# A change to a kernel

A Trainium2 kernel in raw Bass. Each change is traced through the code before it is run; then its result is given, and at the end why.

## The inputs

From the reference program:

~~~python
kernel_name = 'mk_xattn_ffn_d1_seqx_r8_465f9f'
~~~

The reference program's inputs, by name, type and shape:

~~~text
x: float32 [32, 64, 512]
ctx_4096: float32 [32, 64, 512]
L0_xattn_Wq: float32 [512, 4096]
L0_xattn_bq: float32 [4096]
L0_xattn_Wkv: float32 [512, 2048]
L0_xattn_bkv: float32 [2048]
L0_xattn_Wo: float32 [4096, 512]
L0_xattn_bo: float32 [512]
L0_ffn_router_w: float32 [8, 512]
L0_ffn_router_b: float32 [8]
L0_ffn_A: float32 [8, 16, 512]
L0_ffn_Bm: float32 [8, 512, 16]
~~~

## The kernel

This version passes the check below. Parts that the changes do not touch are left out, as marked.

~~~python
from contextlib import ExitStack
from itertools import count
import concourse.bass as bass
import concourse.mybir as mybir
F32 = mybir.dt.float32
F32R = mybir.dt.float32r
ACT = mybir.ActivationFunctionType
ALU = mybir.AluOpType
AX = mybir.AxisListType.X
P = 128
B, L, D = 32, 64, 512
NH, NKV, HD = 32, 8, 128
G = NH // NKV
KC = D // P
# ... lines 15 to 19 left out
DUOS = UNITS // 2
ND = NU // 2
UB = UTOK // L
PAIRS = UB // 2
QR = 32
# ... lines 25 to 27 left out
CHUNKS = 2 * NKV // KVH // 2
PARTS = 2
PTILES = TILES // PARTS
STEPS = PARTS * CHUNKS
E, R = 8, 16
ER = E * R
FN = ER + E
ETILES = 8
EBATCHES = TILES // ETILES
ATT_SCALE = 1.0 / float(HD) ** 0.5
LN_EPS = 1e-5
LORA_SCALE = 8.0 / R
SKIP = -3.0e38
# ... lines 41 to 47 left out
PROD_AT = {name: n for n, name in enumerate(PROD)}
OP_OF = {1: 0, 2: 1, 6: 2, 7: 3, 5: 4, 4: 5, 3: 6}
USE_OF = {op: n for n, op in enumerate(OP_OF[k] for k in (1, 6, 2, 7, 4, 5, 3))}
BUF_OF = {0: 0, 1: 1, 2: 2, 3: 3, 5: 0, 4: 2, 6: 1}
SUMS = [("y", 0), ("y", 1), ("c11", 0), ("c11", 1), ("z", 0), ("z", 1), ("c21", 0), ("c21", 1), ("w", 0), ("c22", 0),
        ("w", 1), ("c22", 1), ("c12", 0), ("c12", 1)]
SUM_AT = {name: n + 1 for n, name in enumerate(SUMS)}
HIGHS = [("c11", 0), ("c11", 1), ("c21", 0), ("c21", 1), ("c22", 0), ("c12", 0), ("c12", 1), ("c22", 1)]
HIGH_AT = {name: n + 1 for n, name in enumerate(HIGHS)}
LOWS = [("c11", 0), ("c11", 1), ("c21", 0), ("c21", 1), ("c22", 0), ("c12", 0), ("c22", 1), ("c12", 1)]
LOW_AT = {name: n + 1 for n, name in enumerate(LOWS)}
FIRST_HIGHS = [("c11", 0), ("c11", 1), ("c21", 0), ("c21", 1), ("c22", 0), ("c12", 0), ("c22", 1), ("c12", 1)]
FIRST_HIGH_AT = {name: n + 1 for n, name in enumerate(FIRST_HIGHS)}
FIRST_LOWS = [("c11", 0), ("c11", 1), ("c21", 0), ("c21", 1), ("c22", 0), ("c12", 0), ("c22", 1), ("c12", 1)]
FIRST_LOW_AT = {name: n + 1 for n, name in enumerate(FIRST_LOWS)}
PLACE = {"c11": (0, 0), "c12": (1, 0), "c21": (0, 2), "c22": (1, 2)}
COMBOS = {2: 2, 4: 1, 3: 3, 6: 4}
def parse(line):
    return [(w.rstrip("0123456789"), int(w.lstrip("abcdefghijklmnopqrstuvwxyzABCDEFGHIJKLMNOPQRSTUVWXYZ")))
            if w[-1].isdigit() else (w,) for w in line.split()]
TENSOR_TAIL = parse(
# ... lines 69 to 75 stand in the diff
    "f2 O2 peak3 n4 olow2 sum3 f3 n5 inv3 n6 Bm n7 f4 pturn3 st8 O3 O4 f5 st9 st10 st11 cb8 olow3 n8 f6 f7 O5 st12 "
    "st13 n9 n10 f8 R0 G0 O6 O7 st14 f9 H0 n11 st15 cb12 f10 f11 n12 n13 f12 f13 n14 n15 f14 f15 "
    "R1 G1 H1 e8 e10 e11 e13 e14 e15")
# ... lines 79 to 81 left out
def start_order():
# ... lines 83 to 85 left out
    for j in range(STEPS):
        part, chunk = j // CHUNKS, j % CHUNKS
        for t in range(PTILES):
            order.append(("V", j, t))
# ... lines 90 to 97 left out
            if j == STEPS - 1:
                order.append(("x", early[t]))
        for b in range(PTILES // 4):
            for k in range(KVH):
                order.append(("K", j, b, k))
                if j == 0 and b == 1:
                    order.append(("x", late[k]))
                if b == 1 and chunk == CHUNKS - 1 and part + 1 < PARTS:
# ... lines 106 to 121 stand in the diff
    with ctx:
        def sb(name, shape, dt=F32):
            return ctx.enter_context(nc.sbuf_tensor(name, shape, dt))
# ... lines 125 to 137 left out
        rb_bc = sb("rb_bc", [P, E])
        rev = sb("rev", [P, E])
# ... lines 140 to 146 left out
        a_rows, bm_rows, router_rows = raw[:, 0, :], raw[:, 1, :], raw[0:E, 2, :]
# ... lines 148 to 154 left out
        (fw_h, bm_h), (fw_l, bm_l) = (
            (m[:, 0:KC * FN].rearrange("p (c n) -> p c n", c=KC), m[:, KC * FN:KC * FN + D])
# ... lines 157 to 161 left out
        parts = sb("parts", [P, 7, D])
        bv_bc = parts[:, SLOTS:SLOTS + 2, :].rearrange("p t d -> p (t d)")
        x_copy = parts[:, 5, :].rearrange("p (c n) -> p c n", c=KC)
        bo_bc = v_raw.rearrange("p n d -> p (n d)")
# ... lines 166 to 175 stand in the diff
        xn = low_or_x.rearrange("p (t d) -> p t d", d=D)
        xn_tail = (k_raw.rearrange("p b l -> p (b l)"), raw[:, KC - 1, :])
        row_max, row_sum, other = (sb(name, [P, 2 * D // QR]) for name in ("row_max", "row_sum", "other"))
        stats = sb("stats", [P, TILES, 6])
        mean, apart = sb("mean", [P, TILES]), sb("apart", [P, 4])
        rstd = sb("rstd", [P, TILES])
# ... lines 182 to 187 stand in the diff
        bias_loaded, small_loaded, bc_loaded = sem("bias_loaded"), sem("small_loaded"), sem("bc_loaded")
        ident_cleared, ident_ready, const_ready = sem("ident_cleared"), sem("ident_ready"), sem("const_ready")
        w_loaded, wo_loaded, k_loaded, v_loaded = sem("w_loaded"), sem("wo_loaded"), sem("k_loaded"), sem("v_loaded")
# ... lines 191 to 193 left out
        kv_stored = {t: sem(f"kv_stored{t}") for t in (0, 1, 2, 3, 4, 6)}
# ... lines 195 to 206 left out
        gate_exp, hw_high = sem("gate_exp"), sem("hw_high")
# ... lines 208 to 213 left out
        ln_step, xn_ready, router_step, hw_ready = sem("ln_step"), sem("xn_ready"), sem("router_step"), sem("hw_ready")
        bias_ready, gate_diff, var_ready = sem("bias_ready"), sem("gate_diff"), sem("var_ready")
# ... lines 216 to 251 left out
        kv_value, kv_free, stored = [], [], {}
        for m, name in enumerate(kv_order):
            kv_free.append(stored.get(kv_slot[m], 0))
            stored[kv_slot[m]] = kv_free[m] + (32 if name[0] == "V" else 16)
            kv_value.append(stored[kv_slot[m]])
# ... lines 257 to 285 left out
            return g_bias[:, PLACE[c][1] + r:PLACE[c][1] + r + 1]
        def w_block(row, col):
# ... lines 288 to 295 stand in the diff
            return (DUO_TASKS * p + PROD_AT[k, r]) % RING
        def out_slot(p, j):
            return (DUO_TASKS * p + len(PROD) + j) % RING
        def high_at(d, c, r):
            return (FIRST_HIGH_AT if isinstance(d, int) and d == 0 else HIGH_AT)[c, r]
        def low_at(d, c, r):
# ... lines 302 to 308 stand in the diff
            return (w_block(0, 0), w_block(0, 1), s2, s3, s1, w_block(1, 1), s4)[op]
        EXPERT_BANKS = ((2, 3, 6), (7, 4, 2))
        def expert_place(t):
            batch, i = t // ETILES, t % ETILES
            return EXPERT_BANKS[batch][i // 3], i % 3
        def expert_banks(batch):
            return [(bank, slice(3 * n, min(3 * n + 3, ETILES))) for n, bank in enumerate(EXPERT_BANKS[batch])]
        block = ctx.enter_context(nc.Block())
        @block.sync
        def _(sp):
# ... lines 319 to 330 left out
            def store_kv(name):
# ... lines 332 to 334 left out
                if name[0] == "V":
                    for i in range(2):
                        sp.dma_start(values_v[:, chunk * KVH:(chunk + 1) * KVH, 2 * (part * PTILES + name[2]) + i, :],
                                     parts[i * L:(i + 1) * L, kv_slot[m], :].rearrange("p (g d) -> p g d", d=HD)
                                     ).then_inc(kv_stored[kv_slot[m]], 16)
                else:
                    r0, c0 = (chunk * KVH + name[3]) * HD, (part * (PTILES // 4) + name[2]) * UTOK
                    sp.dma_start(keys_dram[r0:r0 + HD, c0:c0 + UTOK], parts[:, kv_slot[m], :]).then_inc(kv_stored[kv_slot[m]], 16)
# ... lines 343 to 346 left out
            def values_at(g, T, i):
                rows = values_dram[bass.ds(g * L, L), T * UB * HD:(T + 1) * UB * HD]
# ... lines 349 to 371 left out
            sp.dma_start(bo_bc, bo.rearrange("(a d) -> a d", a=1).broadcast_to([P, D])).then_inc(bc_loaded, 16)
            sp.dma_start(rb_bc[:], router_b.rearrange("(a d) -> a d", a=1).broadcast_to([P, E])).then_inc(bc_loaded, 16)
            for name in START:
                if name[0] in "KV":
# ... lines 376 to 381 left out
                    if name == ("K", STEPS - 1, 0, 0):
                        m = kv_no["K", 0, 0, 0]
                        sp.wait_ge(kv_stored[kv_slot[m]], kv_value[m])
# ... lines 385 to 405 left out
            def opening():
# ... lines 407 to 420 left out
                for t in kv_stored:
                    sp.wait_ge(kv_stored[t], stored[t])
# ... lines 423 to 431 left out
            def duo(g, p):
                d = g * DUOS + p
                last_group = isinstance(g, int) and g == NKV - 1
                last = last_group and p == DUOS - 1
# ... lines 436 to 444 left out
                if p == 1 and last_group:
                    sp.wait_ge(wo_low, (STEPS + g) * KC + KC)
# ... lines 447 to 476 left out
        def _(pool):
# ... lines 478 to 482 left out
            for e in range(E):
                last = nc.gpsimd.memset(rev[:, e:e + 1], float(E - e))
            last.then_inc(const_ready, 1)
# ... lines 486 to 492 left out
            def split_wo(step, chunks):
                for c in chunks:
                    pool.wait_ge(wo_high, step * KC + c + 1)
                    low(wo_l[:, c, :], raw[:, c, :], wo_h[:, c, :]).then_inc(wo_low, 1)
# ... lines 497 to 500 left out
            def query_low(d, c, r):
                pool.wait_ge(q_high, d * 8 + high_at(d, c, r))
                low(q_place(qT_l, c, r), slot_of(c, r).rearrange("p (b l) -> p b l", l=L),
                    q_place(qT_h, c, r)).then_inc(q_low, 1)
            def shift(u, c):
                blocks = slice(c * D // QR, (c + 1) * D // QR)
                pool.wait_ge(peak_done, u * 2 + c + 1)
                nc.gpsimd.tensor_tensor(s[:, blocks, :], s[:, blocks, :],
                                        row_max[:, blocks].unsqueeze(2).broadcast_to([P, D // QR, QR]),
                                        ALU.subtract).then_inc(shifted, 1)
            def normalise(u, c):
                blocks = slice(c * D // QR, (c + 1) * D // QR)
                pool.wait_ge(inv_done, u * 2 + c + 1)
                nc.gpsimd.tensor_tensor(s[:, blocks, :], s[:, blocks, :],
                                        row_sum[:, blocks].unsqueeze(2).broadcast_to([P, D // QR, QR]),
                                        ALU.mult).then_inc(probs_ready, 1)
# ... lines 517 to 529 left out
            def differences(i):
                t = DUO_TILES[i][0]
                pool.wait_ge(diff_step, 2 * i + 2)
                nc.gpsimd.tensor_tensor(t_mem[:, 1], t_mem[:, 0], x_copy[:, 0:2, :], ALU.subtract)
                nc.gpsimd.tensor_tensor(t_mem[:, 3], x_copy[:, 2:4, :], t_mem[:, 0], ALU.subtract).then_inc(diff_ready, 1)
# ... lines 535 to 537 left out
            def residual(t):
                pool.wait_ge(xn_ready, norm_no["x", t] + 1)
                nc.gpsimd.tensor_tensor(y[:, t, :], y[:, t, :], bo_bc, ALU.add).then_inc(resid_ready, 1)
            def opening():
                residual(3)
                residual(7)
                keys_low(0)
                query_low(0, "c11", 0)
                query_low(0, "c11", 1)
# ... lines 547 to 556 stand in the diff
                keys_low(1)
                shift(0, 1)
                normalise(0, 0)
                probs_low(0, 0)
                split_wo(STEPS, [2])
                query_low(1, "c11", 0)
                normalise(0, 1)
                query_low(1, "c11", 1)
                probs_low(0, 1)
                split_wo(STEPS, [3])
                shift(1, 0)
                keys_low(2)
                query_low(1, "c21", 0)
                query_low(1, "c21", 1)
# ... lines 571 to 574 left out
                query_low(1, "c22", 0)
                normalise(1, 1)
                query_low(1, "c12", 0)
                probs_low(1, 1)
                query_low(1, "c22", 1)
                query_low(1, "c12", 1)
# ... lines 581 to 596 left out
            def duo(g, p):
# ... lines 598 to 604 left out
                query_low(d, "c11", 0)
                if p == 1:
                    split_wo(STEPS + g, [2])
                normalise(2 * d - 1, 0)
                if p == 1:
                    split_wo(STEPS + g, [3])
                query_low(d, "c11", 1)
                query_low(d, "c21", 0)
                values_low(2 * d - 1)
                query_low(d, "c21", 1)
# ... lines 615 to 617 left out
                query_low(d, "c22", 0)
                query_low(d, "c12", 0)
                query_low(d, "c22", 1)
                shift(2 * d, 0)
                query_low(d, "c12", 1)
# ... lines 623 to 634 left out
                    split_q(g + 1, [3], False)
                if p == 1 and last_group:
                    root("f", 0)
# ... lines 638 to 645 stand in the diff
            differences(1)
            pool.wait_ge(bc_loaded, 32)
            for t in (8, 12, 9, 13):
                residual(t)
            split_wo(1, range(KC))
# ... lines 651 to 655 left out
            split_wo(2, range(KC))
# ... lines 657 to 662 left out
            split_wo(3, range(KC))
# ... lines 664 to 686 left out
            for t in COPIED:
                m = copy_no["e", t]
                pool.wait_ge(tile_copied, m + 1)
                nc.gpsimd.tensor_tensor(y[:, t, :], parts[:, 3 + m % COPY_SLOTS, :], y[:, t, :], ALU.add).then_inc(tile_added, 1)
        @block.scalar
        def _(act):
# ... lines 693 to 703 left out
            def split_wo(step, chunks):
                act.wait_ge(wo_loaded, step * 16 + 16)
                for c in chunks:
                    high(wo_h[:, c, :], raw[:, c, :]).then_inc(wo_high, 1)
            def split_q(g, ops, first):
                for op in ops:
                    if op in COMBOS:
                        act.wait_ge(combined, g * 4 + COMBOS[op])
                    else:
                        act.wait_ge(w_loaded, (STEPS + g) * 16)
# ... lines 714 to 753 left out
            def values_high(u):
                act.wait_ge(v_loaded, u * 32 + 32)
                high(v_h[:], v_raw[:]).then_inc(v_high, 1)
# ... lines 757 to 762 left out
            def swap(dst, src, blocks):
                for q in (0, 2):
                    act.copy(dst[q * QR:(q + 1) * QR, blocks], src[(q + 1) * QR:(q + 2) * QR, blocks])
                    last = act.copy(dst[(q + 1) * QR:(q + 2) * QR, blocks], src[q * QR:(q + 1) * QR, blocks])
                return last
# ... lines 768 to 776 left out
                act.wait_ge(shifted, u * 2 + c + 1)
                nc.scalar.activation(s[:, blocks, :], s[:, blocks, :], ACT.Exp, scale=ATT_SCALE).then_inc(exp_done, 1)
            def swap_sum(u, c):
# ... lines 780 to 798 stand in the diff
                query_high(0, "c22", 1)
                copy_half(0, 1)
                swap_max(0, 0)
                query_high(0, "c12", 1)
# ... lines 803 to 808 left out
                split_wo(STEPS, [2])
                query_high(1, "c11", 0)
# ... lines 811 to 814 left out
                query_high(1, "c11", 1)
# ... lines 816 to 819 left out
                split_wo(STEPS, [3])
# ... lines 821 to 866 left out
            def duo(g, p):
                d = g * DUOS + p
                last_group = isinstance(g, int) and g == NKV - 1
                split, last = p == 1 and not last_group, p == 1 and last_group
# ... lines 871 to 929 left out
            for name in START:
# ... lines 931 to 935 left out
                elif name[0] == "V" and name[2] == (2 if name[1] % 2 else 4):
                    if name[1] > 0:
                        act.wait_ge(ring_filled, pos["K", name[1] - 1, 1, KVH - 1] + 1)
                    split_wo(name[1], range(KC))
                elif name[0] == "K":
                    step, i = name[1], name[2] * KVH + name[3]
                    if i == 0:
# ... lines 943 to 945 left out
                        else:
                            act.wait_ge(wo_low, STEPS * KC)
# ... lines 948 to 959 left out
            for name in SCALAR_TAIL:
                kind, n = name[0], pos.get(name)
# ... lines 962 to 971 left out
                elif kind == "vhigh":
                    values_high(NU - 1)
# ... lines 974 to 978 left out
                elif kind == "A":
                    act.wait_ge(ring_filled, n + 1)
                    high(fw_h[:, :, 0:ER], banks[:, tail_slot[name], :].rearrange("p (c n) -> p c n", c=KC)).then_inc(small_high, 1)
                elif kind == "router":
                    act.wait_ge(ring_filled, n + 1)
                    high(fw_h[:, :, ER:FN], banks[:, tail_slot[name], 0:KC * E].rearrange("p (c n) -> p c n", c=KC)).then_inc(small_high, 1)
                elif kind == "Bm":
                    act.wait_ge(ring_filled, n + 1)
                    high(bm_h, banks[:, tail_slot[name], :]).then_inc(small_high, 1)
                elif kind == "e":
                    m = copy_no[name]
                    if m >= COPY_SLOTS:
                        act.wait_ge(tile_added, m - COPY_SLOTS + 1)
                    act.wait_ge(ring_filled, n + 1)
# ... lines 993 to 998 stand in the diff
                        act.wait_ge(ring_filled, pos["H", name[1], c] + 1)
                        high(hwT_h[:, name[1], c * 512:(c + 1) * 512], banks[:, tail_slot["H", name[1], c], :]).then_inc(hw_high, 1)
        @block.vector
        def _(dve):
            def low(dst, src, high_part):
                return nc.vector.tensor_tensor(dst, src, high_part.bitcast(F32), ALU.subtract)
            def tile_low(name):
# ... lines 1006 to 1012 left out
                i = [n for n, two in enumerate(DUO_TILES) if t in two][0]
# ... lines 1014 to 1018 left out
                else:
                    if i > 0:
                        dve.wait_ge(diff_low, i)
                    nc.vector.tensor_tensor(t_mem[:, 2], src[:, 0:2, :], x_copy[:, 0:2, :], ALU.subtract).then_inc(diff_step, 1)
                    dve.wait_ge(diff_step, 2 * i + 1)
                    nc.vector.tensor_tensor(t_mem[:, 0], src[:, 2:4, :], t_mem[:, 2], ALU.subtract).then_inc(diff_step, 1)
                    low(xo[:, 6, 1, :, cols], src[:, 2:4, :], xo[:, 6, 0, :, cols]).then_inc(tile_emptied, 1)
            def keys_or_values(name):
# ... lines 1027 to 1029 left out
                if kv_free[m] > 0:
                    dve.wait_ge(kv_stored[kv_slot[m]], kv_free[m])
                dve.wait_ge(ring_filled, n + 1)
                chunk = name[1] % CHUNKS
                if name[0] == "V":
                    ins = nc.vector.tensor_tensor(parts[:, kv_slot[m], :], ring[:, start_slot(n), :],
# ... lines 1036 to 1041 left out
            def combine_w(g, what, first):
                s2, s1, s3, s4 = w_combos(first)
                if what == 1:
                    dve.wait_ge(w_loaded, (STEPS + g) * 16)
# ... lines 1046 to 1050 left out
                    ins = nc.vector.tensor_tensor(s1, w_block(1, 0), w_block(1, 1), ALU.add)
                elif what == 2:
                    dve.wait_ge(combined, 4 * g + 1)
                    ins = nc.vector.tensor_tensor(s2, s1, w_block(0, 0), ALU.subtract)
                elif what == 3:
                    ins = nc.vector.tensor_tensor(s3, w_block(0, 0), w_block(1, 0), ALU.subtract)
                else:
                    dve.wait_ge(combined, 4 * g + 2)
                    ins = nc.vector.tensor_tensor(s4, w_block(0, 1), s2, ALU.subtract)
# ... lines 1060 to 1070 left out
            def ln_combine(kind, t0):
# ... lines 1072 to 1075 left out
                nc.vector.tensor_tensor(mean[:, four], mean_e, mean_o, ALU.add).then_inc(ln_step, 1)
                nc.vector.tensor_tensor(apart[:], mean_e, mean_o, ALU.subtract).then_inc(ln_step, 1)
                nc.vector.tensor_tensor(rstd[:, four], sq_e, sq_o, ALU.add).then_inc(ln_step, 1)
                dve.wait_ge(ln_step, done + 7)
                nc.vector.tensor_scalar(mean[:, four], mean[:, four], 0.5, None, ALU.mult).then_inc(ln_step, 1)
                nc.vector.tensor_tensor(apart[:], apart[:], apart[:], ALU.mult).then_inc(ln_step, 1)
                nc.vector.tensor_scalar(rstd[:, four], rstd[:, four], 1.0 / D, LN_EPS, ALU.mult,
                                        ALU.add).then_inc(ln_step, 1)
                dve.wait_ge(ln_step, done + 10)
                nc.vector.scalar_tensor_tensor(out=rstd[:, four], in0=apart[:], scalar=0.25, in1=rstd[:, four],
                                               op0=ALU.mult, op1=ALU.add).then_inc(var_ready, 1)
            def ln_tile(kind, t):
# ... lines 1088 to 1092 left out
                if kind == "f" and t < 2:
                    dve.wait_ge((k_low, wo_low)[t], (NU, (STEPS + NKV) * KC)[t])
                nc.vector.tensor_scalar(xn_tail[n % 2] if kind == "f" else xn[:, n % 2, :], y[:, t, :],
                                        mean[:, t:t + 1], rstd[:, t:t + 1],
                                        ALU.subtract, ALU.mult).then_inc(xn_ready, 1)
# ... lines 1098 to 1105 left out
            def y_sum(d, p, r):
                dve.wait_ge(copied, d * 2 + r + 1)
                slot_free(d, "c12", r)
                nc.vector.tensor_tensor(slot_of("y", r), product_of(d, p, 6, r), slot_of("x", r), ALU.add).then_inc(summed, 1)
            def z_sum(g, d, p, r):
                slot_free(d, "c22", r)
                if p == 0 and r == 1:
                    dve.wait_ge(w_low, QLOWS + g * OPS + OPS)
                made(d, "y", r)
                nc.vector.tensor_tensor(slot_of("z", r), product_of(d, p, 7, r), slot_of("y", r), ALU.add).then_inc(summed, 1)
            def w_sum(d, p, r):
                made(d, "z", r)
                nc.vector.tensor_tensor(slot_of("w", r), product_of(d, p, 5, r), slot_of("y", r), ALU.add).then_inc(summed, 1)
            def query_sum(d, p, c, r):
# ... lines 1120 to 1122 left out
                elif c == "c21":
                    dve.wait_ge(q_low, d * 8 + low_at(d, "c11", 0))
                made(d, {"c11": "y", "c21": "z", "c22": "c21", "c12": "w"}[c], r)
                nc.vector.scalar_tensor_tensor(out=slot_of(c, r), in0=product_of(d, p, k, r), scalar=q_bias(c, r),
                                               in1=slot_of(what, r), op0=ALU.add, op1=ALU.add).then_inc(summed, 1)
            def s_add(u, c):
# ... lines 1129 to 1132 left out
                whole = sT[:, cols].rearrange("p (n q) -> p n q", n=2)
                nc.vector.tensor_tensor(whole[0:L], att_s[0:L, :, 0, :], half[L:P, c], ALU.add)
                nc.vector.tensor_tensor(whole[L:P], att_s[L:P, :, 1, :], half[0:L, c], ALU.add).then_inc(s_added, 1)
            def s_max(u, c):
# ... lines 1137 to 1140 left out
                nc.vector.tensor_reduce(row_max[:, blocks], s[:, blocks, :], AX, ALU.max).then_inc(max_done, 1)
# ... lines 1142 to 1146 left out
            def s_sum(u, c):
                blocks = slice(c * D // QR, (c + 1) * D // QR)
                dve.wait_ge(exp_done, u * 2 + c + 1)
                nc.vector.tensor_reduce(row_sum[:, blocks], s[:, blocks, :], AX, ALU.add).then_inc(sum_done, 1)
            def s_inverse(u, c):
                blocks = slice(c * D // QR, (c + 1) * D // QR)
                dve.wait_ge(sum_swapped, u * 2 + c + 1)
                nc.vector.tensor_tensor(row_sum[:, blocks], row_sum[:, blocks], other[:, blocks],
                                        ALU.add).then_inc(total_done, 1)
                dve.wait_ge(total_done, u * 2 + c + 1)
                nc.vector.reciprocal(row_sum[:, blocks], row_sum[:, blocks]).then_inc(inv_done, 1)
# ... lines 1158 to 1161 left out
            def add_out(u, T, i, slot):
                t = T * UT + i
                dve.wait_ge(out_filled, u * UT + i + 1)
                nc.vector.tensor_tensor(y[:, t, :], ring[:, slot, :], y[:, t, :], ALU.add).then_inc(y_added, 1)
# ... lines 1166 to 1168 left out
                    out_rows_of(oT_h, c, i)).then_inc(o_low, 1)
            def opening():
                nc.vector.tensor_copy(g_bias[:], bias[:, 0:G]).then_inc(bias_ready, 1)
# ... lines 1172 to 1185 stand in the diff
                query_sum(0, 0, "c22", 0)
                w_sum(0, 0, 1)
                query_sum(0, 0, "c22", 1)
                query_sum(0, 0, "c12", 0)
                s_add(0, 0)
                query_sum(0, 0, "c12", 1)
# ... lines 1192 to 1200 left out
                query_sum(1, 1, "c11", 0)
                query_sum(1, 1, "c11", 1)
                p_turn(0, 0)
                z_sum(0, 1, 1, 0)
                s_sum(0, 1)
                z_sum(0, 1, 1, 1)
# ... lines 1207 to 1217 left out
                query_sum(1, 1, "c22", 0)
# ... lines 1219 to 1264 left out
            def duo(g, p):
                d = g * DUOS + p
                last_group = isinstance(g, int) and g == NKV - 1
                split, last = p == 1 and not last_group, p == 1 and last_group
                def add(j):
# ... lines 1270 to 1315 left out
                add(3)
# ... lines 1317 to 1324 left out
                add(4)
                add(5)
                if last:
# ... lines 1328 to 1333 left out
                if not last:
                    add(6)
                    s_max(2 * d + 1, 0)
                    add(7)
                if not last:
                    s_add(2 * d + 1, 1)
            steps = count(1)
            def chain(ins):
                ins.then_inc(router_step, 1)
# ... lines 1343 to 1382 stand in the diff
                    dve.wait_ge(hw_high, batch * 2 + c + 1)
                    low(hwT_l[:, batch, c * 512:(c + 1) * 512], banks[:, tail_slot["H", batch, c], :],
                        hwT_h[:, batch, c * 512:(c + 1) * 512]).then_inc(ring_emptied, 1)
            dve.wait_ge(const_ready, 2)
            for name in start_vector_order(START):
                kind, n = name[0], pos.get(name)
# ... lines 1389 to 1398 left out
                elif kind == "S":
# ... lines 1400 to 1404 left out
                if name == ("K", STEPS - 1, 0, 2):
# ... lines 1406 to 1414 left out
            for name in VECTOR_TAIL:
                kind, n = name[0], pos.get(name)
                if kind == "O":
# ... lines 1418 to 1420 left out
                    nc.vector.tensor_tensor(y[:, t, :], banks[:, tail_slot[name], :], y[:, t, :], ALU.add).then_inc(y_added, 1)
                elif kind == "e":
                    dve.wait_ge(ring_filled, n + 1)
                    nc.vector.tensor_tensor(y[:, name[1], :], banks[:, tail_slot[name], :], y[:, name[1], :],
                                            ALU.add).then_inc(ring_emptied, 1)
# ... lines 1426 to 1450 left out
                elif kind == "A":
                    dve.wait_ge(small_high, n_small["A"])
                    low(fw_l[:, :, 0:ER], banks[:, tail_slot[name], :].rearrange("p (c n) -> p c n", c=KC), fw_h[:, :, 0:ER]).then_inc(ring_emptied, 1)
                elif kind == "router":
                    dve.wait_ge(small_high, n_small["router"])
                    low(fw_l[:, :, ER:FN], banks[:, tail_slot[name], 0:KC * E].rearrange("p (c n) -> p c n", c=KC), fw_h[:, :, ER:FN]).then_inc(ring_emptied, 1)
                elif kind == "Bm":
                    dve.wait_ge(small_high, n_small["Bm"])
                    low(bm_l, banks[:, tail_slot[name], :], bm_h).then_inc(ring_emptied, 1)
# ... lines 1460 to 1466 left out
        def _(pe):
# ... lines 1468 to 1487 left out
            def turn_columns(dst, src, width=P):
                rows = src.shape[0]
                for c in range(KC):
                    last = nc.tensor.transpose(dst[:, c * width:(c + 1) * width], src[:, c * P:(c + 1) * P],
# ... lines 1492 to 1506 left out
            def values(name):
                _, step, t = name
# ... lines 1509 to 1513 left out
                for c in range(KC):
# ... lines 1515 to 1518 left out
                    last = passes(ring[:, start_slot(n), :], (tokens_h[:, c], tokens_l[:, c]), (wv_h[:, c, :], wv_l[:, c, :]),
                                  c == 0, c == KC - 1)
                last.then_inc(ring_filled, 1)
            def keys(name):
                _, step, b, k = name
                n, cols = pos[name], slice(k * HD, (k + 1) * HD)
                wait_slot(n)
                for c in range(KC):
                    if b == 0 and k == 0:
                        pe.wait_ge(wo_low, step * KC + c + 1)
                    last = passes(ring[:, start_slot(n), :], (wo_h[:, c, cols], wo_l[:, c, cols]),
                                  (cT[b][0][:, c, :], cT[b][1][:, c, :]), c == 0, c == KC - 1)
                last.then_inc(ring_filled, 1)
# ... lines 1532 to 1534 left out
            def product(g, p, k, r):
# ... lines 1536 to 1543 left out
                before = {6: None, 1: None, 2: "x", 7: "y", 4: "c11", 5: "z", 3: "c21"}[k]
                if before == "x":
                    pe.wait_ge(copied, d * 2 + r + 1)
                elif before is not None:
                    pe.wait_ge(summed, d * len(SUMS) + SUM_AT[before, r])
                elif first:
                    pe.wait_ge(ring_emptied, FIRST_UNIT - RING + 1 + n)
                elif second:
                    pe.wait_ge(summed, SUM_AT["c22" if k == 1 else "c12", r])
                else:
                    pe.wait_ge(y_added, d * 8 - 16 + UT + n + 1)
                rows, slot = slice(r * HD, (r + 1) * HD), product_slot(p, k, r)
                for c in range(2):
                    last = passes(ring[:, slot, :], (w_h[:, op, c, rows], w_l[:, op, c, rows]),
                                  (xo[:, buf, 0, c, :], xo[:, buf, 1, c, :]), c == 0, c == 1)
                last.then_inc(prod_filled, 1)
            def out_project(u, slot, i):
                pe.wait_ge(o_low, u * 4 + 2 + i // 2 * 2)
                tok = slice(i * P, (i + 1) * P)
                for h in range(G):
                    last = passes(ring[:, slot, :], (oT_h[:, h, tok], oT_l[:, h, tok]),
                                  (wo_h[:, h, :], wo_l[:, h, :]), h == 0, h == G - 1)
                last.then_inc(out_filled, 1)
            def scores(d, k, c):
                u = 2 * d + k
                pe.wait_ge(q_low, d * 8 + max(low_at(d, name, r) for name in (("c12", "c22") if k else ("c11", "c21")) for r in range(2)))
# ... lines 1570 to 1572 left out
                for b in range(4 * c, 4 * c + 4):
# ... lines 1574 to 1576 left out
                    last = mm(dst, kT[:, b].rearrange("p i l -> p (i l)"), q_l, start=False, stop=True)
                    if b % 2:
                        last.then_inc(scores_filled, 1)
            def outputs(u, c):
# ... lines 1581 to 1590 left out
                for n in range(2 * c, 2 * c + 2):
                    for v, p in ((v_h, pT_h), (v_l, pT_h), (v_h, pT_l)):
                        for i in range(2):
                            keys_of = slice(i * L, (i + 1) * L)
                            last = mm(value_place(u, c, i)[:, n % 2 * G * L:(n % 2 + 1) * G * L], v[keys_of, n, :], p[keys_of, n, :],
                                      start=p is pT_h and v is v_h, stop=p is pT_l)
                            if n % 2 and p is pT_l:
                                last.then_inc(o_filled, 1)
            def out(d, p, j):
                if j < 4:
                    pe.wait_ge(summed, d * len(SUMS) + SUM_AT[("c22", "c12")[j // 2], j % 2])
# ... lines 1602 to 1604 left out
            def opening():
# ... lines 1606 to 1639 left out
                pe.wait_ge(wo_low, STEPS * KC + KC)
# ... lines 1641 to 1654 left out
            def duo(g, p):
# ... lines 1656 to 1671 left out
                if p == 1:
                    pe.wait_ge(wo_low, (STEPS + g) * KC + KC)
# ... lines 1674 to 1688 left out
            def down(t):
                batch = t // ETILES
                bank, place = expert_place(t)
                if t in (0, 3):
                    pe.wait_ge(o_low, (NU - 2) * UT + 2 + bank - 2 + 1)
# ... lines 1694 to 1703 left out
                for c in range(KC):
                    last = passes(expert_mem[:, bank, place, :], (f_h[:, c, :], f_l[:, c, :]),
                                  (fw_h[:, c, :], fw_l[:, c, :]), c == 0, c == KC - 1)
                last.then_inc(experts_filled, 1)
            def turn_products(batch):
                for c in range(2):
                    pe.wait_ge(hw_ready, batch * 3 + 2 + c)
                    name = ("H", batch, c)
                    wait_tail_slot(name)
                    for t in range(4 * c, 4 * c + 4):
                        last = nc.tensor.transpose(banks[:, tail_slot[name], (t % 4) * P:(t % 4 + 1) * P], hw[:, t, :], ident[:])
                    last.then_inc(ring_filled, 1)
            def up(name):
                batch, i = name[1] // ETILES, name[1] % ETILES
                pe.wait_ge(ring_emptied, emptied_at["H", batch, i // 4])
# ... lines 1719 to 1724 left out
            for name in START:
                kind, n = name[0], pos.get(name)
                if kind == "bias":
                    rows = NH + NKV
                    wait_slot(n)
                    pe.wait_ge(bias_loaded, 48)
                    nc.tensor.transpose(ring[:, start_slot(n), 0:rows], bias_rows, ident[0:rows, 0:rows]).then_inc(ring_filled, 1)
# ... lines 1732 to 1749 left out
            for name in TENSOR_TAIL:
# ... lines 1751 to 1756 left out
                elif kind == "A":
                    pe.wait_ge(small_loaded, 16 * (2 + KC))
                    wait_tail_slot(name)
                    turn_columns(banks[:, tail_slot[name], :], a_rows).then_inc(ring_filled, 1)
                elif kind == "router":
                    pe.wait_ge(small_loaded, 16 * (2 + KC))
                    wait_tail_slot(name)
                    turn_columns(banks[:, tail_slot[name], :], router_rows, E).then_inc(ring_filled, 1)
                elif kind == "Bm":
                    wait_tail_slot(name)
                    turn_columns(banks[:, tail_slot[name], :], bm_rows).then_inc(ring_filled, 1)
# ... lines 1768 to 1794 left out
~~~

## The check

Each version is built for the chip and then run in the instruction-level simulator with its race detector on. The run must end, and the outputs must be finite and agree with the reference within bounds. A version can fail by a data race, a semaphore race, a deadlock, NaN or inf, wrong values, a read of memory that it has not written, or a refusal by the build. The simulator fills memory that was never written with NaN and refuses most reads of bytes that still belong to an earlier tile.

## Change 1, to the kernel above

~~~diff
--- before.py
+++ after.py
@@ -69,7 +69,8 @@
     "PV0 A PV1 O0 f0 f1 router O1 O2 f2 D0 D1 f3 Bm PV2 D2 f4 O3 D3 f5 O4 D4 PV3 O5 f6 f7 D5 D6 f8 D7 f9 f10 O6 O7 "
     "H0 D8 D9 f11 D10 f12 D11 f13 D12 f14 D13 f15 D14 D15 e0 e1 e2 e3 e4 e5 H1 e6 e7 e8 e9 e10 e11 e12 e13 e14 e15")
 COPIED = (0, 1, 2, 3, 4, 5, 6, 7, 9, 12)
-LATE_BANKS = (0, 1, 3, 6)
+LATE_BANKS = (0, 1, 6)
+CHOICE_BANK = 3
 COPY_SLOTS = 4
 VECTOR_TAIL = parse(
     "y6 max2 y7 olow0 n0 n1 sadd3 A olow1 O0 peak2 st4 max3 router sum2 f0 n2 inv2 st5 O1 n3 f1 pturn2 st6 st7 cb4 "
@@ -106,16 +107,17 @@
                     order.append(("c", (part + 1) * PTILES + k))
     return order
 def start_vector_order(order):
-    after = {("V", 0, 3): [("S", 8)], ("V", 0, 5): [("S", 12)], ("V", 0, 6): [("n", 8), ("n", 12)],
+    after = {("V", 0, 7): [("S", 8)], ("K", 0, 0, 0): [("S", 12)], ("K", 0, 0, 2): [("n", 8), ("n", 12)],
              ("V", 1, 3): [("n", 10), ("n", 14)],
              ("V", 2, 5): [("S", 0)], ("K", 2, 0, 0): [("S", 4)], ("K", 2, 1, 3): [("n", 0), ("n", 4)]}
+    before = {}
     runs = ([8, 12, 9, 13], [10, 14, 11, 15], [0, 4, 1, 5, 2, 6, 3, 7])
     for run in runs:
         for a, b in zip(run, run[2:]):
-            after["x", a] = [("n", b)]
+            before["x", a] = [("n", b)]
     steps = []
     for name in order:
-        steps += [name] + after.get(name, [])
+        steps += before.get(name, []) + [name] + after.get(name, [])
     return steps
 def build(nc, x, ctx_in, wq, bq, wkv, bkv, wo, bo, router_w, router_b, A, Bm, out, keys_dram, values_dram):
     ctx = ExitStack()
@@ -166,10 +168,6 @@
         sT = sb("sT", [P, 2 * D])
         t_mem = sT.rearrange("p (o k n) -> p o k n", o=4, k=2)
         hw = parts[:, 0:2, :].rearrange("p t d -> p (t d)").rearrange("p (t n) -> p t n", n=ER)
-        lg, lg2, sel1, sel2, mark = (
-            parts[:, 2, i * ETILES * E:(i + 1) * ETILES * E].rearrange("p (t e) -> p t e", e=E) for i in range(5))
-        m1, m2, top, diff, gate1, gate2 = (
-            parts[:, 2, 5 * ETILES * E + i * ETILES:5 * ETILES * E + (i + 1) * ETILES] for i in range(6))
         low_or_x = sb("low_or_x", [P, 2 * D])
         half = low_or_x.rearrange("p (c n q) -> p c n q", c=2, q=G * L)
         s = low_or_x.rearrange("p (n l) -> p n l", l=QR)
@@ -182,6 +180,17 @@
         exponent = sb("exponent", [P, 4])
         hwT_h, hwT_l = (o.rearrange("p h n -> p (h n)").rearrange("p (k n) -> p k n", k=EBATCHES) for o in (oT_h, oT_l))
         banks = ctx.enter_context(nc.psum_tensor("banks", [P, RING + 4, 512], F32))
+        def choice(batch):
+            tiles, rows = ({}, {})
+            for n, name in enumerate(("lg", "lg2", "sel1", "sel2", "mark", "both1")):
+                shared = batch > 0 and name not in ("sel1",)
+                mem = banks[:, CHOICE_BANK, :] if shared else parts[:, 2, :]
+                tiles[name] = mem[:, n * ETILES * E:(n + 1) * ETILES * E].rearrange("p (t e) -> p t e", e=E)
+            for n, name in enumerate(("m1", "m2", "top", "diff", "whole", "gate1", "gate2")):
+                mem = banks[:, CHOICE_BANK, :] if batch > 0 and name in ("diff", "whole") else parts[:, 2, :]
+                rows[name] = mem[:, 7 * ETILES * E + n * ETILES:7 * ETILES * E + (n + 1) * ETILES]
+            both = parts[:, 2, 6 * ETILES * E:7 * ETILES * E].rearrange("p (t e) -> p t e", e=E)
+            return tiles, rows, both
         ring, att, turn = banks[:, 0:RING, :], banks[:, RING:RING + 2, :], banks[:, RING + 2:RING + 4, :]
         att_s = att.rearrange("p n (b q) -> p n b q", b=2)
         expert_mem = banks[:, :, 0:3 * FN].rearrange("p n (k f) -> p n k f", f=FN)
@@ -288,8 +297,9 @@
             return raw[:, 2 * col:2 * col + 2, row * HALF:(row + 1) * HALF]
         def slot_of(name, r):
             if name == "c21":
-                return parts[:, 6 if r == 0 else 0, :]
-            return parts[:, {"x": 0, "c11": 0, "y": 2, "w": 2, "c12": 2, "z": 4, "c22": 4}[name] + r, :]
+                return parts[:, 4 if r == 0 else 5, :]
+            return parts[:, {"x": (5, 6), "c11": (5, 6), "y": (2, 0), "w": (2, 0), "c12": (2, 0), "z": (1, 3),
+                             "c22": (1, 3)}[name][r], :]
         def start_slot(n):
             return (n - FIRST_UNIT) % RING
         def product_slot(p, k, r):
@@ -302,7 +312,7 @@
             return (FIRST_LOW_AT if isinstance(d, int) and d == 0 else LOW_AT)[c, r]
         def w_combos(first):
             memory = (low_or_x[:, 0:D], low_or_x[:, D:2 * D], sT[:, 0:D], sT[:, D:2 * D]) if first else (
-                parts[:, 3, :], parts[:, 6, :], parts[:, 4, :], parts[:, 5, :])
+                parts[:, 0, :], parts[:, 4, :], parts[:, 1, :], parts[:, 3, :])
             return [m.rearrange("p (k n) -> p k n", k=2) for m in memory]
         def w_source(op, first):
             s2, s1, s3, s4 = w_combos(first)
@@ -547,10 +557,10 @@
                 query_low(0, "c21", 0)
                 query_low(0, "c21", 1)
                 split_wo(STEPS, [0])
+                query_low(0, "c22", 0)
                 values_low(0)
-                query_low(0, "c22", 0)
+                query_low(0, "c12", 0)
                 split_wo(STEPS, [1])
-                query_low(0, "c12", 0)
                 query_low(0, "c22", 1)
                 shift(0, 0)
                 query_low(0, "c12", 1)
@@ -638,8 +648,8 @@
                 shift(2 * d + 1, 0)
                 if split:
                     split_q(g + 1, [5, 4, 6], False)
+            split_wo(0, range(KC))
             root("x", 8)
-            split_wo(0, range(KC))
             root("x", 12)
             split_wv(1)
             differences(0)
@@ -780,19 +790,18 @@
                 act.wait_ge(sum_done, u * 2 + c + 1)
                 swap(other, row_sum, slice(c * D // QR, (c + 1) * D // QR)).then_inc(sum_swapped, 1)
             def opening():
-                act.wait_ge(kv_stored[0], stored[0])
                 first_product(0, 0, 0)
-                act.wait_ge(kv_stored[1], stored[1])
+                act.wait_ge(kv_stored[6], stored[6])
                 first_product(0, 0, 1)
                 keys_high(0)
                 query_high(0, "c11", 0)
                 query_high(0, "c11", 1)
-                split_wo(STEPS, [0])
-                values_high(0)
                 query_high(0, "c21", 0)
                 query_high(0, "c21", 1)
+                split_wo(STEPS, [0])
                 query_high(0, "c22", 0)
                 copy_half(0, 0)
+                values_high(0)
                 split_wo(STEPS, [1])
                 query_high(0, "c12", 0)
                 first_product(1, 1, 0)
@@ -993,6 +1002,7 @@
                     act.copy(parts[:, 3 + m % COPY_SLOTS, :], banks[:, tail_slot[name], :]).then_inc(tile_copied, 1)
                 elif kind == "G":
                     act.wait_ge(gate_diff, name[1] + 1)
+                    diff = choice(name[1])[1]["diff"]
                     nc.scalar.activation(diff, diff, ACT.Exp).then_inc(gate_exp, 1)
                 else:
                     for c in range(2):
@@ -1172,14 +1182,15 @@
                 dve.wait_ge(bias_ready, 1)
                 dve.wait_ge(kv_stored[2], stored[2])
                 y_sum(0, 0, 0)
-                dve.wait_ge(kv_stored[3], stored[3])
+                dve.wait_ge(kv_stored[0], stored[0])
                 y_sum(0, 0, 1)
                 query_sum(0, 0, "c11", 0)
                 query_sum(0, 0, "c11", 1)
+                dve.wait_ge(kv_stored[1], stored[1])
+                z_sum(0, 0, 0, 0)
+                dve.wait_ge(kv_stored[3], stored[3])
+                z_sum(0, 0, 0, 1)
                 dve.wait_ge(kv_stored[4], stored[4])
-                z_sum(0, 0, 0, 0)
-                z_sum(0, 0, 0, 1)
-                dve.wait_ge(kv_stored[6], stored[6])
                 query_sum(0, 0, "c21", 0)
                 query_sum(0, 0, "c21", 1)
                 w_sum(0, 0, 0)
@@ -1343,40 +1354,45 @@
                 dve.wait_ge(router_step, next(steps))
             def over(v):
                 return v.unsqueeze(2).broadcast_to([P, ETILES, E])
-            def first_max(values, peak, sel):
-                chain(nc.vector.tensor_reduce(peak, values, AX, ALU.max))
-                if values is lg2:
-                    nc.vector.tensor_tensor(diff, m2, m1, ALU.subtract).then_inc(gate_diff, 1)
-                chain(nc.vector.tensor_tensor(mark, values, over(peak), ALU.is_ge))
+            def first_max(batch, values, peak, sel):
+                tiles, rows, _ = choice(batch)
+                mark, top = tiles["mark"], rows["top"]
+                chain(nc.vector.tensor_reduce(rows[peak], tiles[values], AX, ALU.max))
+                if peak == "m2":
+                    nc.vector.tensor_tensor(rows["diff"], rows["m2"], rows["m1"], ALU.subtract).then_inc(gate_diff, 1)
+                chain(nc.vector.tensor_tensor(mark, tiles[values], over(rows[peak]), ALU.is_ge))
                 chain(nc.vector.tensor_tensor(mark, mark, rev[:].unsqueeze(1).broadcast_to([P, ETILES, E]), ALU.mult))
                 chain(nc.vector.tensor_reduce(top, mark, AX, ALU.max))
-                chain(nc.vector.tensor_tensor(sel, mark, over(top), ALU.is_equal))
+                chain(nc.vector.tensor_tensor(tiles[sel], mark, over(top), ALU.is_equal))
             def router_choice(batch):
+                tiles = choice(batch)[0]
                 dve.wait_ge(experts_filled, (batch + 1) * ETILES)
                 for bank, ts in expert_banks(batch):
                     n = ts.stop - ts.start
-                    last = nc.vector.tensor_tensor(lg[:, ts, :], expert_mem[:, bank, 0:n, ER:FN],
+                    last = nc.vector.tensor_tensor(tiles["lg"][:, ts, :], expert_mem[:, bank, 0:n, ER:FN],
                                                    rb_bc[:].unsqueeze(1).broadcast_to([P, n, E]), ALU.add)
                 chain(last)
-                first_max(lg, m1, sel1)
-                chain(nc.vector.scalar_tensor_tensor(out=lg2, in0=sel1, scalar=SKIP, in1=lg, op0=ALU.mult, op1=ALU.add))
-                first_max(lg2, m2, sel2)
+                first_max(batch, "lg", "m1", "sel1")
+                chain(nc.vector.scalar_tensor_tensor(out=tiles["lg2"], in0=tiles["sel1"], scalar=SKIP, in1=tiles["lg"],
+                                                     op0=ALU.mult, op1=ALU.add))
+                first_max(batch, "lg2", "m2", "sel2")
             def router_gates(batch):
+                tiles, rows, both = choice(batch)
                 dve.wait_ge(gate_exp, batch + 1)
-                chain(nc.vector.tensor_scalar(top, diff, 1.0, 1.0 / LORA_SCALE, ALU.add, ALU.mult))
-                chain(nc.vector.reciprocal(gate1, top))
-                nc.vector.tensor_tensor(sel1, sel1, over(gate1), ALU.mult).then_inc(router_step, 1)
+                chain(nc.vector.tensor_scalar(rows["whole"], rows["diff"], 1.0, 1.0 / LORA_SCALE, ALU.add, ALU.mult))
+                chain(nc.vector.reciprocal(rows["gate1"], rows["whole"]))
+                nc.vector.tensor_tensor(tiles["both1"], tiles["sel1"], over(rows["gate1"]), ALU.mult).then_inc(router_step, 1)
                 next(steps)
-                chain(nc.vector.tensor_tensor(gate2, gate1, diff, ALU.mult))
-                chain(nc.vector.tensor_tensor(sel2, sel2, over(gate2), ALU.mult))
-                chain(nc.vector.tensor_tensor(sel1, sel1, sel2, ALU.add))
+                chain(nc.vector.tensor_tensor(rows["gate2"], rows["gate1"], rows["diff"], ALU.mult))
+                chain(nc.vector.tensor_tensor(both, tiles["sel2"], over(rows["gate2"]), ALU.mult))
+                chain(nc.vector.tensor_tensor(both, tiles["both1"], both, ALU.add))
                 if batch > 0:
                     dve.wait_ge(ring_filled, pos["H", batch - 1, 1] + 1)
                 for bank, ts in expert_banks(batch):
                     n = ts.stop - ts.start
                     nc.vector.tensor_tensor(hw[:, ts, :].rearrange("p t (e r) -> p t e r", e=E),
                                             expert_mem[:, bank, 0:n, 0:ER].rearrange("p t (e r) -> p t e r", e=E),
-                                            sel1[:, ts, :].unsqueeze(3).broadcast_to([P, n, E, R]),
+                                            both[:, ts, :].unsqueeze(3).broadcast_to([P, n, E, R]),
                                             ALU.mult).then_inc(hw_ready, 1)
             def hw_lows(batch):
                 for c in range(2):
~~~

### Trace

1. Hunks in order.
- `LATE_BANKS` drops bank 3; new `CHOICE_BANK = 3`.
- `start_vector_order`: S8, S12, n8, n12 move later; the `after["x", a]` entries become `before`.
- The SBUF names `lg … gate2` in `parts[:, 2, :]` go.
- `choice(batch)` is new: batch 1 puts lg, lg2, sel2, mark, both1, diff and whole in PSUM bank 3.
- `slot_of` and `w_combos` renumber the `parts` slots.
- Pool: `values_low(0)` after c22, c12 before split 1; `split_wo(0)` before `root("x", 8)`.
- ACT opening: waits on `kv_stored[6]` only; split 0 and `values_high(0)` move later.
- ACT `G` takes `diff` from `choice`.
- DVE opening: waits on `kv_stored` 2, 0, 1, 3, 4.
- Router functions use the `choice` dictionaries, with separate `both1`, `both`, `whole`.

2. Slot renumbering. Old to new is 0→5, 1→6, 2→2, 3→0, 4→1, 5→3, 6→4. x/c11 (0,1)→(5,6); y/w/c12 (2,3)→(2,0); z/c22 (4,5)→(1,3); c21 (6,0)→(4,5). `w_combos` 3,6,4,5→0,4,1,3. The map is one to one, so relations between query slots hold, for example c21 r=1 on c11 r=0's slot, guarded by `dve.wait_ge(q_low, d * 8 + low_at(d, "c11", 0))`.

3. Are the first writes guarded against the key and value stores? x r=1 in slot 6 follows `act.wait_ge(kv_stored[6], stored[6])`. y takes slots 2 and 0 after those waits; z takes 1 and 3 after theirs; c21 r=0 takes 4 after its own. Slot 5 has no store: `kv_stored` names 0, 1, 2, 3, 4, 6. That part closes.

4. Slot 5 also holds `x_copy`, and `bv_bc` starts at `SLOTS`, a constant left out. `first_product(0, 0, 0)` now writes slot 5 with no `kv_stored` wait before it. The `bv_bc` reads are DVE V additions; the first product on PE waits `ring_emptied`, which follows those units. For `x_copy`, the last pool `differences` read ends in `diff_ready`, whose waiter is on a left-out line, so this place cannot be closed fully. Nothing printed shows it failing.

5. Start order. Pool does `split_wo(0)`, then root 8, then root 12. DVE S12 now stands after ("K",0,0,0), a unit for which PE needs `pe.wait_ge(wo_low, step * KC + c + 1)`. With `split_wo(0)` first, pool supplies `wo_low` 4 before root 12 blocks on S12. ACT's `split_wo(0)` sits at ("V",0,4), before any late x, and needs no root. No cycle: the pool swap is what permits the later S12.

6. `before["x", 8] = n 9`, `x12: n13`, `x10: n11`, `x14: n15`, `x0: n1`, up to `x6: n7`. Normalised rows alternate in `xn[:, n % 2, :]`, so n9 reuses n8's half. The wait for the transpose of x8 is on left-out lines of `ln_tile`. PE can transpose x8 once n8 exists (after ("K",0,0,2), before the x8 entry), so DVE blocking at n9 does not block that transpose. The order 8, 12, 9, 13 of the n entries is unchanged.

7. ACT and pool opening. ACT now does c21 highs, split 0, c22 r=0, `copy_half(0, 0)`, then `values_high(0)`. Pool does the c21 lows, split 0, c22 r=0, then `values_low(0)`. Could pool's later wait for values stop the scores that `copy_half` needs? `scores` needs the c11 and c21 lows, which pool issues before `values_low(0)`. The query order still matches `FIRST_HIGHS` and `FIRST_LOWS`. No cycle appears.

8. `choice` extents. Tiles: n*64 for n = 0..5, ending at 384. `both`: 384..448 of `parts[:, 2, :]`. Rows: 448 + 8n for n = 0..6, ending at 504 of 512. All fit in one 2 KiB bank and no two names overlap.

9. Operand legality, batch 1. The Trainium skill's PSUM page allows a VectorE instruction at most one tensor input from PSUM. lg = expert bank + `rb_bc` (SBUF); mark = lg against m1 (SBUF); lg2 = sel1 (SBUF) with lg; both1 = sel1 × gate1, both SBUF; gate2 = gate1 × diff; both = sel2 × gate2, then both1 + both (SBUF). Each has at most one PSUM tensor. All are fp32, and no GpSimd instruction touches the bank. It closes.

10. Who else uses bank 3? `EXPERT_BANKS = ((2, 3, 6), (7, 4, 2))`: batch 0 has D3–D5 there, read by DVE in G0, before R1 in DVE order. R1 waits for 16 tiles before writing lg. Bank 3 is out of `LATE_BANKS`, so later tail slots avoid it. The slot assignment is left out; whether three late banks leave e0–e5 and H1 free of a cycle depends on it and on the ACT order. No printed line shows a cycle there.

11. `steps` accounting. Each `first_max` has four chained increments, lg and lg2 one each. `both1` increments with `next(steps)` and the following chain waits on the total. The `gate_diff` instruction has its own semaphore. `if peak == "m2"` runs once per batch, giving 1 then 2. Counts agree.

12. Does anything keep DVE out of bank 3 while ACT is in it? In batch 1, DVE issues `nc.vector.tensor_tensor(rows["diff"], rows["m2"], rows["m1"], ALU.subtract).then_inc(gate_diff, 1)`, writing bank 3 columns 472–480. It goes straight on to `chain(nc.vector.tensor_tensor(mark, tiles[values], over(rows[peak]), ALU.is_ge))`, which reads lg2 and writes mark in bank 3. After that come mark × rev, the reduction of mark and sel2, all in bank 3.

13. ACT waits only `act.wait_ge(gate_diff, name[1] + 1)`, that is 2, then runs `nc.scalar.activation(diff, diff, ACT.Exp)`, reading and writing bank 3 on all four quadrants. DVE's first wait on ACT is `dve.wait_ge(gate_exp, batch + 1)` in `router_gates`, after sel2. Between `gate_diff` = 2 and sel2's completion, four DVE instructions on bank 3 have no order with the Exp. The chain waits are on `router_step`, which ACT does not read.

14. Is it harmless because the columns differ (diff 472–480, lg2 64–128, mark 256–320)? No byte is shared. But the Trainium skill's PSUM page says ScalarE and VectorE accesses to one bank × quadrant collide even at disjoint columns, reads included, and that a guard must go by bank. Batch 0 is clear because its diff and mark lie in SBUF, as both did before the change for either batch. Could ACT always start late? Even if it is busy with copies when `gate_diff` arrives, no wait makes it follow sel2.

15. Batch 1, rest of the gates: `whole`, gate1, gate2 and both follow `gate_exp`, so DVE has bank 3 alone. The exposed window is only that of step 13.

16. Weighing. The renumbering, the start order and the one-PSUM-input rule hold where lines are printed; `x_copy` and the late-slot assignment remain partly unseen. The fault that the printed lines show is in batch 1: the ScalarE Exp on `diff` and the VectorE mark/sel2 work share bank 3 with no semaphore between them. A detector that counts bank conflicts should report it; one that looks only at bytes would let it pass. The forecast is a race in the form of a PSUM bank conflict.

Verdict before the run: it fails with a data race (chance of passing: 36 in 100).

### Result

The version failed with a data race.

~~~text
PsumBankConflict: PSUM bank conflict (core 0): Activation READ(banks) and the earlier DVE WRITE(banks) both use PSUM bank 3, partitions 0-31, and nothing orders them: the earlier instruction is DVE instruction #1393 and engine Activation is only synchronized with DVE instructions through #1389.
Prior Instruction I-4364 : DVE TensorTensor wait:S[router_step]>=29 out=[dt.float32@banks_set+1728:[[4096, 128], [1, 64]]] in=[dt.float32@banks_set+1792:[[4096, 128], [1, 64]], dt.float32@parts_set+1488:[[3584, 128], [1, 8], [0, 8]]] op=AluOpType.is_equal  update:S[router_step]++1
Current Instruction I-2549 : ACT Activation wait:S[gate_diff]>=2 out=[dt.float32@banks_set+2008:[[4096, 128], [1, 8]]] in=[dt.float32@banks_set+2008:[[4096, 128], [1, 8]], 0, 1, 0] func=ActivationFunctionType.Exp  update:S[gate_exp]++1
~~~

## Trying a fix

Step 13 found it: offset 2008 is `diff` (bank 3, column 472), while DVE #1393 writes sel2 (1728) from mark (1792). Activation is ordered only through #1389, the `gate_diff` subtraction. Keeping batch 1's `diff` in SBUF removes ScalarE from bank 3 without another wait.

~~~diff
--- before.py
+++ after.py
@@ -188,5 +188,5 @@
                 tiles[name] = mem[:, n * ETILES * E:(n + 1) * ETILES * E].rearrange("p (t e) -> p t e", e=E)
             for n, name in enumerate(("m1", "m2", "top", "diff", "whole", "gate1", "gate2")):
-                mem = banks[:, CHOICE_BANK, :] if batch > 0 and name in ("diff", "whole") else parts[:, 2, :]
+                mem = banks[:, CHOICE_BANK, :] if batch > 0 and name == "whole" else parts[:, 2, :]
                 rows[name] = mem[:, 7 * ETILES * E + n * ETILES:7 * ETILES * E + (n + 1) * ETILES]
             both = parts[:, 2, 6 * ETILES * E:7 * ETILES * E].rearrange("p (t e) -> p t e", e=E)
~~~

The Exp then touches only `parts[:, 2, :]`, columns 472 to 480, disjoint from the other names there. Batch 0's last read of that `diff` is chained before batch 1 writes it, and `whole` stays in bank 3 behind `gate_exp`. No count or wait changes, and no instruction gains a PSUM input. What remains is a hidden fault in the slot renumbering or the late tail slots, which printed lines cannot settle. Chance of passing: 87 in 100.

The patched version passed the check.

The pass confirms that with batch 1's `diff` in SBUF the reported pair is gone and no second fault shows under the check; the patched version was not run on a chip. This is a cure: the Exp now has no operand in bank 3, and no wait was added. It gives up one part of the change, the move of that `diff` into PSUM, while `whole` stays there.

## Why change 1 failed

By the Trainium skill's PSUM page, order between engines goes by bank and quadrant, not by address. Before the change `diff` and `mark` lay in SBUF, where disjoint columns were enough. On a chip an overlap of two such accesses raises `PSUM_COLLISION`; a colliding read mostly gets wrong data and a colliding write is mostly dropped, though a write that collided only with a read landed intact where that was measured.

The trace in hindsight. Steps 13 and 14 decided it, and step 13's count of four unordered DVE instructions holds.

Step 11 is false in "Each `first_max` has four chained increments": there are five. With five, batch 0 takes 18 counts and `top` in batch 1 makes 29, the count for which the printed is_equal waits.

Step 5 is false in "the pool swap is what permits the later S12": before the swap `split_wo(0, range(KC))` already stood ahead of `root("x", 12)`.

Step 16's doubt over bytes or banks is settled: the detector counts bank conflicts. Steps 4 and 10 rested on left-out lines; the patched version leaves `slot_of` and `LATE_BANKS` as the change made them, so under the check those parts pass.

To carry over. When a scratch tile used by both ScalarE and VectorE moves from SBUF into a PSUM bank, list every other VectorE or TensorE access to the same quadrants of that bank that no wait orders before or after ScalarE's access; for VectorE, look between the semaphore ScalarE waits on and the one it raises; disjoint columns do not protect them.
